# A change to a kernel

A Trainium2 kernel in raw Bass. Each change is traced through the code before it is run; then its result is given, and at the end why.

## The inputs

From the reference program:

~~~python
kernel_name = 'mk_conv_seq_d1_conv_nhwc512_ba675f'
_drawn_inputs = setup_inputs
def setup_inputs(seed: int = 0):
    np.random.seed(seed)
    _w = jnp.asarray
    def _rec_inputs():
        import jax
        import jax.numpy as jnp
        _gk = jax.random.key(seed)
        x = 7.22e-05 + 1 * jax.random.normal(jax.random.fold_in(_gk, 1), (16, 32, 32, 512), jnp.float32)
        return x
    x = _rec_inputs()
    def _L0_conv_setup():
        import jax, jax.numpy as jnp
        import numpy as np
        GROUPS = 32
        EPS = 1e-05
        HEAD_DIM = 64
        def group_norm(x, gamma, beta):
            B, L, C = x.shape
            g = x.reshape(B, L, GROUPS, C // GROUPS)
            mean = g.mean(axis=(1, 3), keepdims=True)
            var = g.var(axis=(1, 3), keepdims=True)
            g = (g - mean) * jax.lax.rsqrt(var + EPS)
            return g.reshape(B, L, C) * gamma + beta
        key = jax.random.key(seed)
        ks = jax.random.split(key, 4)
        B, H, W, C = (16, 32, 32, 512)
        x = jax.random.normal(ks[0], (B, H, W, C), dtype=jnp.float32)
        timesteps = jax.random.randint(ks[1], (B,), 0, 1000)
        gamma = jnp.ones((C,), jnp.float32)
        beta = jnp.zeros((C,), jnp.float32)
        w_qkv = jax.random.normal(ks[2], (C, 3 * C), dtype=jnp.float32) * (1.0 / np.sqrt(C))
        b_qkv = jnp.zeros((3 * C,), jnp.float32)
        w_out = jax.random.normal(ks[3], (C, C), dtype=jnp.float32) * (1.0 / np.sqrt(C))
        b_out = jnp.zeros((C,), jnp.float32)
        return {'x': x, 'timesteps': timesteps, 'gamma': gamma, 'beta': beta, 'w_qkv': w_qkv, 'b_qkv': b_qkv, 'w_out': w_out, 'b_out': b_out}
    _L0_conv_all = _L0_conv_setup()
    _L0_conv_in = {k: v for k, v in _L0_conv_all.items() if k in ('timesteps', 'gamma', 'beta', 'w_qkv', 'b_qkv', 'w_out', 'b_out', )}
    del _L0_conv_all
    return {
        "x": x,
        "L0_conv_timesteps": _L0_conv_in["timesteps"],
        "L0_conv_gamma": _L0_conv_in["gamma"],
        "L0_conv_beta": _L0_conv_in["beta"],
        "L0_conv_w_qkv": _L0_conv_in["w_qkv"],
        "L0_conv_b_qkv": _L0_conv_in["b_qkv"],
        "L0_conv_w_out": _L0_conv_in["w_out"],
        "L0_conv_b_out": _L0_conv_in["b_out"],
    }
def setup_inputs(seed=0):
    import zlib
    import numpy as np
    out = dict(_drawn_inputs(seed))
    spreads = {'L0_conv_gamma': (1.0, 0.2),
     'L0_conv_beta': (0.0, 0.1),
     'L0_conv_b_qkv': (0.0, 0.1),
     'L0_conv_b_out': (0.0, 0.1)}
    factors = {}
    for name, (base, spread) in spreads.items():
        noise = np.random.default_rng([zlib.crc32(name.encode()), seed]).standard_normal(out[name].shape)
        drawn = base * np.exp(spread * noise) if base else spread * noise
        out[name] = jnp.asarray(drawn.astype(out[name].dtype))
    for name, factor in factors.items():
        out[name] = (out[name] * factor).astype(out[name].dtype)
    return out
~~~

## The kernel

This version passes the check below. Parts that the changes do not touch are left out, as marked.

~~~python
from contextlib import ExitStack
import concourse.bass as bass
from concourse import mybir
F32 = mybir.dt.float32
F32R = mybir.dt.float32r
ALU = mybir.AluOpType
ACT = mybir.ActivationFunctionType
AX_X = mybir.AxisListType.X
P = 128
BATCH, HH, WW, C = 16, 32, 32, 512
L = HH * WW
D = 64
NH = C // D
NPAIR = NH // 2
CT = C // P
TT = L // P
HALF = 512
NHALF = L // HALF
GROUPS = 32
GC = C // GROUPS
EPS = 1e-5
SCALE = 1.0 / 8.0
STEPS = NH * TT
LAG = 2
NSLOT = 4
NRES = 4
QK_ITEMS = 2 * NHALF
def schedule(prepare_next):
    ahead = [[] for _ in range(STEPS + 1)]
    behind = [[] for _ in range(STEPS + 1)]
    def project(pair, steps):
        for i in range(QK_ITEMS):
            job = (pair, i // NHALF, i % NHALF)
            a, b = steps[2 * i:2 * i + 2]
            ahead[a] += [("qk_part", *job, 0), ("qk_part", *job, 1)]
            ahead[b] += [("qk_part", *job, 2), ("qk", *job)]
    def maxima(h, steps):
        for qt, s in enumerate(steps):
            ahead[s].insert(0, ("max", h, qt, 0))
            (behind if s < STEPS else ahead)[s].append(("max", h, qt, 1))
    for pair in range(1, NPAIR):
        end = 16 * pair - 10
        project(pair, [max(0, s) for s in (end - 8, end - 7, end - 5, end - 4, end - 3, end - 2, end - 1, end)])
    for h in range(1, NH):
        at = 8 * (h - 1) - 1
        maxima(h, [max(0, at), max(0, at + 1), at + 2, at + 3, at + 4, at + 5, at + 6, at + 6])
        ahead[at + 7].append(("max_row", h))
    for h in range(NH - 1):
        ahead[8 * h + 10].append(("denominator", h))
        ahead[8 * h + 11].append(("reciprocal_row", h))
    tail = ahead[STEPS]
    if prepare_next:
        for tt in range(TT):
            ahead[39 + tt].append(("x", tt))
        ahead[47].append(("group_mean",))
        ahead[48].append(("group_var",))
        project(0, range(50, 58))
        maxima(0, [58, 59, 60, 61, 62, 63, 63, 63])
        tail += [("v", 0), ("v", 1), ("max_row", 0), ("v", 2), ("denominator", NH - 1), ("v", 3)]
        tail += [("reciprocal_row", NH - 1)] + [("v", tt) for tt in range(4, TT)]
    else:
        tail += [("denominator", NH - 1), ("reciprocal_row", NH - 1)]
    tail += [("out", tt) for tt in range(TT)]
    return ahead, behind
def first_schedule():
    jobs = [("x", tt) for tt in range(TT)] + [("group_mean",), ("group_var",)]
    for i in range(QK_ITEMS):
        job = (0, i // NHALF, i % NHALF)
        jobs += [("qk_part", *job, ct) for ct in range(CT - 1)] + [("qk", *job)]
    jobs += [("max", 0, qt, half) for qt in range(TT) for half in range(NHALF)]
    return [jobs + [("max_row", 0)] + [("v", tt) for tt in range(TT)]], [[]]
class Jobs:
    def __init__(self, schedule, alternate):
        self.ahead, self.behind = schedule
        self.bank, self.no, self.total = {}, {}, [0, 0]
        for a, b in zip(self.ahead, self.behind):
            for job in (j for j in a + b if j[0] != "qk_part"):
                if alternate:
                    bank = len(self.no) % 2
                elif job[0] in ("v", "out"):
                    bank = job[1] % 2
                else:
                    bank = 0 if job[0] == "qk" else 1
                self.bank[job], self.no[job] = bank, self.total[bank]
                self.total[bank] += 1
FIRST = Jobs(first_schedule(), True)
LOOP = Jobs(schedule(True), False)
LAST = Jobs(schedule(False), False)
class Body:
    def __init__(self, b, prepares, jobs, loops):
        self.b = b
        self.prepares = prepares
        self.jobs, self.loops = jobs, loops
    def bank(self, job):
        return self.jobs.bank[("qk", *job[1:4]) if job[0] == "qk_part" else job]
    def before(self, bank):
        return 0 if self.loops is None else self.loops * LOOP.total[bank] + FIRST.total[bank]
    def free(self, job):
        return self.before(self.bank(job)) + self.jobs.no[job]
    def done(self, job):
        return self.before(self.bank(job)) + (self.jobs.no[job] + 1)
def build(nc, x, gamma, beta, w_qkv, b_qkv, w_out, b_out, out):
    x_flat = x.rearrange("b h w c -> (b h w c)")
    out_flat = out.rearrange("b h w c -> (b h w c)")
    with ExitStack() as ctx:
        def sb(name, shape, dt=F32):
            return ctx.enter_context(nc.sbuf_tensor(name, shape, dt))
        def ps(name, shape):
            return ctx.enter_context(nc.psum_tensor(name, shape, F32))
        def sem(name):
            return ctx.enter_context(nc.semaphore(name))
# ... lines 112 to 123 left out
        xn = sb("xn", [P, CT, L])
        bn = sb("bn", [P, CT, NHALF, 6])
        carrier = sb("carrier", [P, 1])
        chan = sb("chan", [P, CT, 2])
# ... lines 128 to 133 left out
        mul = sb("mul", [P, CT])
        off = sb("off", [P, CT])
# ... lines 136 to 149 left out
        recip_t = sb("recip_t", [TT, P])
        side = sb("side", [P, L])
        o_cat = sb("o_cat", [P, NPAIR, L])
        recip_dram = nc.dram_tensor("recip_dram", [TT, P], F32, kind="Internal").ap()
        def res(tt):
            return prob[:, (tt % NRES) // 2, (tt % 2) * HALF:(tt % 2 + 1) * HALF]
        scores = ps("scores", [P, 2, L])
        pv = ps("pv", [P, L])
        spare = ps("spare", [P, 2, HALF])
# ... lines 159 to 162 left out
        s_stat = sem("s_stat")
        s_rstd = sem("s_rstd")
        s_xn = sem("s_xn")
        s_filled = [sem(f"s_filled{i}") for i in range(2)]
        s_taken = [sem(f"s_taken{i}") for i in range(2)]
# ... lines 168 to 171 left out
        s_rowmax = sem("s_rowmax")
        s_shift = sem("s_shift")
        s_scores = sem("s_scores")
        s_exp = sem("s_exp")
        s_hi = sem("s_hi")
        s_lo = sem("s_lo")
        s_sum = sem("s_sum")
        s_pv = sem("s_pv")
        s_o_low = sem("s_o_low")
        s_o = sem("s_o")
        s_recip_row = sem("s_recip_row")
        s_recip_all = sem("s_recip_all")
        s_o_norm = sem("s_o_norm")
        s_res = [sem(f"s_res{i}") for i in range(NRES)]
        s_res_bias = sem("s_res_bias")
        s_store = [sem(f"s_store{i}") for i in range(NRES)]
        NLOAD = 16 * (2 * CT + 2 + 2 * 2 + 2)
        NCONST = 4
        NSTAT = 7
        NSUM = TT - 1
        first = Body(None, 0, FIRST, None)
        last = Body(BATCH - 1, None, LAST, BATCH - 1)
        def looped(b):
            return Body(b, b + 1, LOOP, b)
        def half(i):
            return slice(i * HALF, (i + 1) * HALF)
        def tile(i):
            return slice(i * P, (i + 1) * P)
        def tokens(dram, start):
            return dram[bass.ds(start, P * C)].rearrange("(p c) -> p c", c=C)
        def image_of(body, h):
            return body.prepares if h == 0 else body.b
        block = ctx.enter_context(nc.Block())
        @block.sync
        def _(sp):
            def early(value):
                return value if isinstance(value, int) else sp.snap(value)
            def start_of(n, tt):
                return early(n * (L * C) + tt * P * C)
# ... lines 211 to 225 left out
            def recip_rows(body, job):
                h = job[1]
                rows = slice(D * (h % 2), D * (h % 2) + D)
                sp.wait_ge(s_taken[body.bank(job)], body.done(job))
                sp.dma_start(recip_dram[:, :], recip_t[:, :]).then_inc(s_recip_row, 16)
                sp.wait_ge(s_recip_row, body.b * (16 * NH) + 16 * (h + 1))
                sp.dma_start(side[rows, :],
                             recip_dram.rearrange("(a t) p -> a (t p)", a=1).broadcast_to([D, L])
                             ).then_inc(s_recip_all, 16)
            def load_res(body, tt):
                b = body.b
                start = start_of(b, tt)
# ... lines 238 to 290 left out
        def _(pe):
            def project(job, bank, ct):
                pair, which, i = job[1:4]
                return pe.matmul(bank, wqkv[:, ct, which * C + pair * P:which * C + (pair + 1) * P],
                                 xn[:, ct, half(i)], start=(ct == 0), stop=(ct == CT - 1), skip_group_check=True)
            def do(body, job):
                kind = job[0]
                if kind == "qk_part":
                    whole = ("qk", *job[1:4])
                    bank = spare[:, body.bank(whole), :]
                    if job[4] == 0:
# ... lines 302 to 329 left out
                elif kind == "max":
                    _, h, qt, i = job
                    if h % 2 == 0 and qt == 0 and i == 0:
                        made = [("qk", h // 2, which, j) for which in range(2) for j in range(NHALF)]
                        other = [j for j in made if body.bank(j) != body.bank(job)]
                        if other:
                            pe.wait_ge(s_taken[body.bank(other[-1])], body.done(other[-1]))
                    mm = pe.matmul(bank, q_twin[:, h % NSLOT, tile(qt)], k_stack[:, h % NSLOT, half(i)],
                                   start=True, stop=True)
                elif kind == "max_row":
                    h = job[1]
                    pe.wait_ge(s_rowmax, image_of(body, h) * NH + (h + 1))
                    mm = pe.transpose(bank[0:TT, 0:P], mrow[:, :], ident[:, :])
                elif kind == "denominator":
                    h = job[1]
# ... lines 345 to 361 left out
            def step_scores(b, s):
                h, kt = s // TT, s % TT
                slot = h % NSLOT
                if kt == 0:
                    pe.wait_ge(s_shift, b * (16 * NH) + 16 * (h + 1))
                pe.wait_ge(s_exp, b * STEPS + max(s - 1, 0))
                for i in range(NHALF):
                    pe.matmul(scores[:, s % 2, half(i)], k_stack[:, slot, tile(kt)], q_twin[:, slot, half(i)],
                              start=True, stop=False)
                for i in range(NHALF):
                    mm = pe.matmul(scores[:, s % 2, half(i)], k_aug[:, slot, tile(kt)], q_aug[:, slot, half(i)],
                                   start=False, stop=True)
                mm.then_inc(s_scores, 1)
            def step_pv(b, s):
                h, kt = s // TT, s % TT
                if kt == 0:
                    pe.wait_ge(s_o, b * NH + h)
                v = v_stack[:, kt, h // 2, 2 * (h % 2):2 * (h % 2) + 2, :].rearrange("p a d -> p (a d)")
                pe.wait_ge(s_hi, b * STEPS + (s + 1))
                for i in range(NHALF):
                    pe.matmul(pv[:, half(i)], v, prob_hi[:, s % 2, half(i)], start=(kt == 0), stop=False)
                pe.wait_ge(s_lo, b * STEPS + (s + 1))
                for i in range(NHALF):
                    mm = pe.matmul(pv[:, half(i)], v, prob_lo[:, s % 2, half(i)], start=False,
                                   stop=(kt == TT - 1))
                mm.then_inc(s_pv, 1)
            def run(body):
                for bank in range(2):
                    pe.wait_ge(s_taken[bank], body.before(bank))
                for s, (ahead, behind) in enumerate(zip(body.jobs.ahead, body.jobs.behind)):
                    if s < STEPS:
                        step_scores(body.b, s)
                    for n, job in enumerate(ahead):
                        if s == STEPS and n < LAG:
                            step_pv(body.b, s - LAG + n)
                        do(body, job)
                    if LAG <= s < STEPS:
                        step_pv(body.b, s - LAG)
                    for job in behind:
                        do(body, job)
# ... lines 402 to 414 left out
        def _(act):
            def do(body, job):
                kind = job[0]
                bank = spare[:, body.bank(job), :]
                taken = s_taken[body.bank(job)]
                if kind in ("x", "qk", "v", "max_row", "reciprocal_row"):
                    act.wait_ge(s_filled[body.bank(job)], body.done(job))
                if kind == "x":
                    act.activation(xn[:, :, tile(job[1])], bank.rearrange("p (t c) -> p t c", t=CT), ACT.Copy
                                   ).then_inc(taken, 1)
                if kind == "qk":
                    _, pair, which, i = job
                    for e in range(2):
                        slot = (2 * pair + e) % NSLOT
                        rows = slice(D * e, D * e + D)
                        for to in ((q_twin[0:D, slot, half(i)], q_twin[D:P, slot, half(i)]),
                                   (k_stack[0:D, slot, half(i)], k_aug[0:D, slot, half(i)]))[which]:
                            hi = act.activation(to, bank[rows, :], ACT.Identity, bias=bqk[rows, which, pair:pair + 1])
                    hi.then_inc(s_qk_hi, 1)
                if kind == "v":
                    act.activation(v_stack[:, job[1], :, 0::3, :],
                                   bank.rearrange("p (a e d) -> p a e d", e=2, d=D), ACT.Copy).then_inc(s_v_hi, 1)
                if kind == "max_row":
                    h = job[1]
                    if body is not first:
                        act.wait_ge(s_shift, image_of(body, h) * (16 * NH) + 16 * h)
                    act.activation(neg_max[:, :], bank[0:TT, 0:P], ACT.Copy, scale=-1.0).then_inc(taken, 1)
                if kind == "reciprocal_row":
                    act.wait_ge(s_recip_row, body.b * (16 * NH) + 16 * job[1])
                    act.activation(recip_t[:, :], bank[0:TT, 0:P], ACT.Copy).then_inc(taken, 1)
            def step_exp(b, s):
                act.wait_ge(s_scores, b * STEPS + (s + 1))
                if s < 2:
                    for i in range(NRES):
                        act.wait_ge(s_store[i], b * 32)
                else:
                    h, kt = (s - 2) // TT, (s - 2) % TT
                    act.wait_ge(s_lo, b * STEPS + (s - 1))
                    act.wait_ge(s_sum, b * (NH * NSUM) + NSUM * h + max(kt, 1))
                act.activation(prob[:, s % 2, :], scores[:, s % 2, :], ACT.Exp, scale=SCALE).then_inc(s_exp, 1)
            def step_hi(b, s):
                act.wait_ge(s_exp, b * STEPS + (s + 1))
                act.wait_ge(s_pv, b * STEPS + max(s - 1, 0))
                act.activation(prob_hi[:, s % 2, :], prob[:, s % 2, :], ACT.Copy).then_inc(s_hi, 1)
            def take_o_low(b, h):
                act.wait_ge(s_pv, b * STEPS + TT * (h + 1))
                act.wait_ge(s_o_norm, b * NH + max(h - 1, 0))
                to, frm = D * (h % 2), D * (1 - h % 2)
                act.activation(side[to:to + D, :], pv[frm:frm + D, :], ACT.Copy).then_inc(s_o_low, 1)
            def run(body):
                for s, (ahead, behind) in enumerate(zip(body.jobs.ahead, body.jobs.behind)):
                    if s < STEPS:
                        step_exp(body.b, s)
                    else:
                        take_o_low(body.b, NH - 1)
                    for job in ahead:
                        do(body, job)
                    if s < STEPS:
                        if s > TT and (s - LAG + 1) % TT == 0:
                            take_o_low(body.b, (s - LAG + 1) // TT - 1)
                        step_hi(body.b, s)
                    for job in behind:
                        do(body, job)
            act.wait_ge(s_load, NLOAD)
            for job in FIRST.ahead[0]:
                do(first, job)
            with act.Fori(0, BATCH - 1) as b:
# ... lines 482 to 484 left out
        def _(dve):
            def do(body, job):
                kind, n = job[0], body.prepares
                bank = spare[:, body.bank(job), :]
                taken = s_taken[body.bank(job)]
                if kind in ("group_mean", "group_var", "max", "denominator", "out"):
                    dve.wait_ge(s_filled[body.bank(job)], body.done(job))
                if kind == "x" and job[1] == TT - 1:
                    for tt in (TT - 2, TT - 1):
                        dve.wait_ge(s_taken[body.bank(("x", tt))], body.done(("x", tt)))
                    for ct in range(CT):
                        for i in range(NHALF):
                            a = dve.bn_stats(bn[:, ct, i, :], xn[:, ct, half(i)])
                    a.then_inc(s_stat, 1)
                    dve.wait_ge(s_stat, n * NSTAT + 1)
                    dve.memset(carrier[:, :], 0.0)
                    for ct in range(CT):
                        a = dve.bn_aggr(chan[:, ct, :], bn[:, ct, :, :])
                    a.then_inc(s_stat, 1)
                if kind == "group_mean":
                    dve.tensor_copy(grp[:, :, :].rearrange("p t s -> p (t s)"), bank[:, 0:2 * CT]).then_inc(taken, 1)
                    dve.wait_ge(taken, body.done(job))
                    dve.tensor_tensor(dev[:, :], chan[:, :, 0], grp[:, :, 0], ALU.subtract).then_inc(s_stat, 1)
                    dve.wait_ge(s_stat, n * NSTAT + 3)
                    dve.tensor_tensor(dev2[:, :], dev[:, :], dev[:, :], ALU.mult).then_inc(s_stat, 1)
                if kind == "group_var":
# ... lines 511 to 515 left out
                    dve.tensor_tensor(moff[:, :], grp[:, :, 0], mul[:, :], ALU.mult).then_inc(s_stat, 1)
                    dve.wait_ge(s_stat, n * NSTAT + 6)
                    dve.tensor_tensor(off[:, :], beta_c[:, :], moff[:, :], ALU.subtract).then_inc(s_stat, 1)
                    dve.wait_ge(s_stat, n * NSTAT + 7)
                    for ct in range(CT):
                        dve.tensor_scalar(xn[:, ct, :], xn[:, ct, :], mul[:, ct:ct + 1], off[:, ct:ct + 1],
                                          ALU.mult, ALU.add).then_inc(s_xn, 1)
                if kind == "qk":
                    _, pair, which, i = job
                    before = image_of(body, pair) * (NPAIR * QK_ITEMS)
                    dve.wait_ge(s_qk_hi, before + (QK_ITEMS * pair + which * NHALF + i + 1))
                    for e in range(2):
                        slot = (2 * pair + e) % NSLOT
# ... lines 529 to 538 left out
                                      v_stack[:, tt, :, 0::3, :], ALU.subtract).then_inc(taken, 1)
                if kind == "max":
                    _, h, qt, i = job
                    dve.tensor_reduce(mx[:, qt, i:i + 1], bank, AX_X, ALU.max).then_inc(taken, 1)
                    if qt == TT - 1 and i == NHALF - 1:
                        for j in range(NHALF):
                            end = ("max", h, qt, j)
                            dve.wait_ge(s_taken[body.bank(end)], body.done(end))
                        dve.tensor_tensor(mrow[:, :], mx[:, :, 0], mx[:, :, 1], ALU.max).then_inc(s_rowmax, 1)
                if kind == "denominator":
                    dve.reciprocal(recip[:, :], bank[:, 0:TT]).then_inc(taken, 1)
# ... lines 550 to 552 left out
                    dve.tensor_tensor(res(tt), bank, res(tt), ALU.add).then_inc(taken, 1)
            def step_lo(b, s):
                dve.wait_ge(s_hi, b * STEPS + (s + 1))
                dve.wait_ge(s_pv, b * STEPS + max(s - 1, 0))
                dve.tensor_tensor(prob_lo[:, s % 2, :], prob[:, s % 2, :], prob_hi[:, s % 2, :], ALU.subtract
                                  ).then_inc(s_lo, 1)
            def add_o(b, h):
                rows = slice(D * (h % 2), D * (h % 2) + D)
                dve.wait_ge(s_o_low, b * NH + (h + 1))
                dve.tensor_tensor(o_cat[rows, h // 2, :], pv[rows, :], side[rows, :], ALU.add).then_inc(s_o, 1)
            def run(body):
                for s, (ahead, behind) in enumerate(zip(body.jobs.ahead, body.jobs.behind)):
                    if s == STEPS:
                        add_o(body.b, NH - 1)
                    for job in ahead + behind:
                        do(body, job)
                    if s < STEPS:
                        if s > TT and (s - LAG + 1) % TT == 0:
                            add_o(body.b, (s - LAG + 1) // TT - 1)
                        step_lo(body.b, s)
            dve.memset(ones[:, :], 1.0).then_inc(s_const, 1)
            dve.memset(k_aug[D:D + 1, :, :].bitcast(F32), 1.0).then_inc(s_const, 1)
            dve.memset(side[:, half(1)], 1.0).then_inc(s_bias, 1)
            dve.wait_ge(s_load, NLOAD)
            dve.wait_ge(s_bias, 1)
# ... lines 578 to 588 left out
        def _(pool):
            def do(body, s, job):
                kind, b = job[0], body.b
                if kind == "group_var":
                    pool.wait_ge(s_taken[body.bank(job)], body.done(job))
                    pool.tensor_tensor(rstd[:, :], gvar[:, :], power[:, :], ALU.pow).then_inc(s_rstd, 1)
                if kind == "reciprocal_row":
                    h = job[1]
                    rows = slice(D * (h % 2), D * (h % 2) + D)
                    pool.wait_ge(s_sum, b * (NH * NSUM) + NSUM * (s // TT) + s % TT)
                    pool.wait_ge(s_o, b * NH + (h + 1))
                    pool.wait_ge(s_recip_all, b * (16 * NH) + 16 * (h + 1))
                    pool.tensor_tensor(o_cat[rows, h // 2, :], o_cat[rows, h // 2, :], side[rows, :], ALU.mult
                                       ).then_inc(s_o_norm, 1)
                    pool.wait_ge(s_o_norm, b * NH + (h + 1))
                if kind == "out":
                    tt = job[1]
                    pool.wait_ge(s_res[tt % NRES], b * 32 + 16 * (tt // NRES + 1))
                    pool.tensor_tensor(res(tt), res(tt), bias_all[:, :], ALU.add).then_inc(s_res_bias, 1)
            def step_sum(b, s):
                h, kt = s // TT, s % TT
                total = key_sum[:, h % 2, :]
                pool.wait_ge(s_exp, b * STEPS + (s + 1))
                if kt == 1:
                    if h >= 2:
                        pool.wait_ge(s_recip_row, b * (16 * NH) + 16 * (h - 1))
                    pool.tensor_tensor(total, prob[:, 0, :], prob[:, 1, :], ALU.add).then_inc(s_sum, 1)
                else:
                    pool.wait_ge(s_sum, b * (NH * NSUM) + NSUM * h + (kt - 1))
                    pool.tensor_tensor(total, total, prob[:, s % 2, :], ALU.add).then_inc(s_sum, 1)
            def run(body):
                for s, (ahead, behind) in enumerate(zip(body.jobs.ahead, body.jobs.behind)):
                    if s < STEPS and s % TT:
                        step_sum(body.b, s)
                    for job in ahead + behind:
                        do(body, s, job)
            pool.memset(ident[:, :], 0.0).then_inc(s_build, 1)
            pool.memset(group[:, :], 1.0 / GC).then_inc(s_build, 1)
            pool.memset(power[:, :], -0.5).then_inc(s_build, 1)
            pool.wait_ge(s_build, 3)
            pool.affine_select(out=ident[:, :], in_=ident[:, :], compare_op=ALU.not_equal, fill=1.0, base=0,
                               pattern=[[-1, P]], channel_multiplier=1).then_inc(s_const, 1)
            blocks = group[:, :].rearrange("p (g c) -> p g c", c=GC)
            pool.affine_select(out=blocks, in_=blocks, compare_op=ALU.is_ge, fill=0.0, base=0,
                               pattern=[[-GC, P // GC], [0, GC]], channel_multiplier=1).then_inc(s_build, 1)
            pool.wait_ge(s_build, 4)
            pool.affine_select(out=blocks, in_=blocks, compare_op=ALU.is_ge, fill=0.0, base=GC - 1,
                               pattern=[[GC, P // GC], [0, GC]], channel_multiplier=-1).then_inc(s_const, 1)
            pool.wait_ge(s_bias, 6)
            for job in FIRST.ahead[0]:
                do(first, 0, job)
            with pool.Fori(0, BATCH - 1) as b:
                run(looped(b))
            run(last)
_INS = {"x": "x", "L0_conv_gamma": "gamma", "L0_conv_beta": "beta", "L0_conv_w_qkv": "w_qkv",
        "L0_conv_b_qkv": "b_qkv", "L0_conv_w_out": "w_out", "L0_conv_b_out": "b_out"}
def kernel(**inputs):
# ... lines 646 to 650 left out
    for name, arg in _INS.items():
        a = np.ascontiguousarray(inputs[name])
        arrays[f"in_{arg}"] = a
        args[arg] = nc.dram_tensor(f"in_{arg}", a.shape, mybir.dt.from_np(a.dtype), kind="ExternalInput").ap()
    out = nc.dram_tensor("out_0", (BATCH, HH, WW, C), F32, kind="ExternalOutput").ap()
# ... lines 656 to 659 left out
~~~

## The check

Each version is built for the chip and then run in the instruction-level simulator with its race detector on. The run must end, and the outputs must be finite and agree with the reference within bounds. A version can fail by a data race, a semaphore race, a deadlock, NaN or inf, wrong values, a read of memory that it has not written, or a refusal by the build. The simulator fills memory that was never written with NaN and refuses most reads of bytes that still belong to an earlier tile.

## Change 1, to the kernel above

~~~diff
--- before.py
+++ after.py
@@ -25,67 +25,106 @@
 NSLOT = 4
 NRES = 4
 QK_ITEMS = 2 * NHALF
+PV_COST, PART_COST = 0.9, 0.86
+COST = {"x": 0.5, "group_mean": 0.1, "group_var": 0.1, "qk": 0.86, "v": 3.5, "max": 0.2, "max_row": 0.2,
+        "denominator": 1.8, "reciprocal_row": 0.2, "out": 3.5}
+READ = {"x": 0.8, "group_mean": 0.3, "group_var": 0.3, "qk": 3.5, "v": 1.5, "max": 0.8, "max_row": 0.4,
+        "denominator": 0.4, "reciprocal_row": 0.4, "out": 0.8}
+NO_BANK = ("qk_part", "statistics", "normalize")
+def of_next(job):
+    kind, n = job[0], job[1]
+    return kind in ("qk", "qk_part") and (n == 0 or job[1:4] in EARLY) or kind in ("max", "max_row") and n < 2
+EARLY = [(1, 0, 0)]
+def whole_qk(job):
+    return [("qk_part", *job, ct) for ct in range(CT - 1)] + [("qk", *job)]
 def schedule(prepare_next):
     ahead = [[] for _ in range(STEPS + 1)]
     behind = [[] for _ in range(STEPS + 1)]
-    def project(pair, steps):
-        for i in range(QK_ITEMS):
-            job = (pair, i // NHALF, i % NHALF)
-            a, b = steps[2 * i:2 * i + 2]
-            ahead[a] += [("qk_part", *job, 0), ("qk_part", *job, 1)]
-            ahead[b] += [("qk_part", *job, 2), ("qk", *job)]
+    def project(jobs, start):
+        for i, job in enumerate(jobs):
+            entries = whole_qk(job)
+            behind[start + 2 * i] += entries[:2]
+            behind[start + 2 * i + 1] += entries[2:]
     def maxima(h, steps):
         for qt, s in enumerate(steps):
-            ahead[s].insert(0, ("max", h, qt, 0))
-            (behind if s < STEPS else ahead)[s].append(("max", h, qt, 1))
+            ahead[s].append(("max", h, qt, 0))
+            behind[s].append(("max", h, qt, 1))
+    def qk_jobs(pair):
+        return [(pair, i // NHALF, i % NHALF) for i in range(QK_ITEMS)]
     for pair in range(1, NPAIR):
-        end = 16 * pair - 10
-        project(pair, [max(0, s) for s in (end - 8, end - 7, end - 5, end - 4, end - 3, end - 2, end - 1, end)])
-    for h in range(1, NH):
-        at = 8 * (h - 1) - 1
-        maxima(h, [max(0, at), max(0, at + 1), at + 2, at + 3, at + 4, at + 5, at + 6, at + 6])
-        ahead[at + 7].append(("max_row", h))
+        jobs = [job for job in qk_jobs(pair) if job not in EARLY]
+        project(jobs, 0 if pair == 1 else 16 * pair - 18)
+    if prepare_next:
+        for tt in range(TT):
+            behind[38 + tt].append(("x", tt))
+        for i in range(CT):
+            behind[38 + TT // 2 + i].append(("statistics", i, 0))
+        for i in range(CT):
+            behind[38 + TT + i // 2].append(("statistics", i, 1))
+        behind[48].append(("group_mean",))
+        behind[49].append(("group_var",))
+        for i in range(CT):
+            behind[50 + i // 2].append(("normalize", i))
+        project(qk_jobs(0), 51)
+        maxima(0, range(59, 64))
+    for h in range(2, NH):
+        at = 8 * (h - 1) - 2
+        maxima(h, range(at, at + 8))
+        behind[at + 8].append(("max_row", h))
     for h in range(NH - 1):
-        ahead[8 * h + 10].append(("denominator", h))
-        ahead[8 * h + 11].append(("reciprocal_row", h))
+        behind[8 * h + 9].append(("denominator", h))
+        behind[8 * h + 10].append(("reciprocal_row", h))
     tail = ahead[STEPS]
     if prepare_next:
+        max0 = [("max", 0, qt, i) for qt in range(5, TT) for i in range(NHALF)]
+        max1 = [("max", 1, qt, i) for qt in range(TT) for i in range(NHALF)]
+        tail += [("v", 0), *max0[:2], ("v", 1), ("denominator", NH - 1), *max0[2:4], ("v", 2)]
+        tail += [("reciprocal_row", NH - 1), *max0[4:], *whole_qk(EARLY[0]), ("max_row", 0)]
         for tt in range(TT):
-            ahead[39 + tt].append(("x", tt))
-        ahead[47].append(("group_mean",))
-        ahead[48].append(("group_var",))
-        project(0, range(50, 58))
-        maxima(0, [58, 59, 60, 61, 62, 63, 63, 63])
-        tail += [("v", 0), ("v", 1), ("max_row", 0), ("v", 2), ("denominator", NH - 1), ("v", 3)]
-        tail += [("reciprocal_row", NH - 1)] + [("v", tt) for tt in range(4, TT)]
+            tail += [("out", tt), *max1[2 * tt:2 * tt + 2]]
+        tail += [("v", 3), ("max_row", 1)] + [("v", tt) for tt in range(4, TT)]
     else:
-        tail += [("denominator", NH - 1), ("reciprocal_row", NH - 1)]
-    tail += [("out", tt) for tt in range(TT)]
+        tail += [("denominator", NH - 1), ("reciprocal_row", NH - 1)] + [("out", tt) for tt in range(TT)]
     return ahead, behind
 def first_schedule():
-    jobs = [("x", tt) for tt in range(TT)] + [("group_mean",), ("group_var",)]
+    jobs = [("x", tt) for tt in range(TT)] + [("statistics", ct, i) for i in range(NHALF) for ct in range(CT)]
+    jobs += [("group_mean",), ("group_var",)] + [("normalize", ct) for ct in range(CT)]
     for i in range(QK_ITEMS):
-        job = (0, i // NHALF, i % NHALF)
-        jobs += [("qk_part", *job, ct) for ct in range(CT - 1)] + [("qk", *job)]
-    jobs += [("max", 0, qt, half) for qt in range(TT) for half in range(NHALF)]
-    return [jobs + [("max_row", 0)] + [("v", tt) for tt in range(TT)]], [[]]
+        jobs += whole_qk((0, i // NHALF, i % NHALF))
+    jobs += [("max", 0, qt, half) for qt in range(TT) for half in range(NHALF)] + [("max_row", 0)]
+    for job in EARLY:
+        jobs += whole_qk(job)
+    jobs += [("max", 1, qt, half) for qt in range(TT) for half in range(NHALF)] + [("max_row", 1)]
+    return [jobs + [("v", tt) for tt in range(TT)]], [[]]
 class Jobs:
-    def __init__(self, schedule, alternate):
+    def __init__(self, schedule):
         self.ahead, self.behind = schedule
         self.bank, self.no, self.total = {}, {}, [0, 0]
+        now, free, held = 0.0, [0.0, 0.0], None
         for a, b in zip(self.ahead, self.behind):
-            for job in (j for j in a + b if j[0] != "qk_part"):
-                if alternate:
-                    bank = len(self.no) % 2
-                elif job[0] in ("v", "out"):
-                    bank = job[1] % 2
-                else:
-                    bank = 0 if job[0] == "qk" else 1
-                self.bank[job], self.no[job] = bank, self.total[bank]
-                self.total[bank] += 1
-FIRST = Jobs(first_schedule(), True)
-LOOP = Jobs(schedule(True), False)
-LAST = Jobs(schedule(False), False)
+            now += PV_COST
+            for n, job in enumerate(a + b):
+                if n == len(a):
+                    now += PV_COST
+                part = job[0] == "qk_part"
+                whole = ("qk", *job[1:4]) if part else job
+                if job[0] in NO_BANK and not part:
+                    continue
+                if whole not in self.bank:
+                    bank = 0 if free[0] <= free[1] else 1
+                    if held is not None:
+                        bank = 1 - held
+                    self.bank[whole], self.no[whole] = bank, self.total[bank]
+                    self.total[bank] += 1
+                bank = self.bank[whole]
+                now = max(now, free[bank]) + (PART_COST if part else COST[job[0]])
+                if job[0] in ("qk", "qk_part"):
+                    held = bank if part else None
+                if not part:
+                    free[bank] = now + READ[job[0]]
+FIRST = Jobs(first_schedule())
+LOOP = Jobs(schedule(True))
+LAST = Jobs(schedule(False))
 class Body:
     def __init__(self, b, prepares, jobs, loops):
         self.b = b
@@ -150,7 +189,7 @@
         recip_t = sb("recip_t", [TT, P])
         side = sb("side", [P, L])
         o_cat = sb("o_cat", [P, NPAIR, L])
-        recip_dram = nc.dram_tensor("recip_dram", [TT, P], F32, kind="Internal").ap()
+        recip_dram = nc.dram_tensor("recip_dram", [2, TT, P], F32, kind="Internal").ap()
         def res(tt):
             return prob[:, (tt % NRES) // 2, (tt % 2) * HALF:(tt % 2 + 1) * HALF]
         scores = ps("scores", [P, 2, L])
@@ -180,7 +219,7 @@
         s_o_low = sem("s_o_low")
         s_o = sem("s_o")
         s_recip_row = sem("s_recip_row")
-        s_recip_all = sem("s_recip_all")
+        s_recip_all = [sem(f"s_recip_all{i}") for i in range(2)]
         s_o_norm = sem("s_o_norm")
         s_res = [sem(f"s_res{i}") for i in range(NRES)]
         s_res_bias = sem("s_res_bias")
@@ -199,8 +238,13 @@
             return slice(i * P, (i + 1) * P)
         def tokens(dram, start):
             return dram[bass.ds(start, P * C)].rearrange("(p c) -> p c", c=C)
-        def image_of(body, h):
-            return body.prepares if h == 0 else body.b
+        def image_of(body, job):
+            return body.prepares if of_next(job) else body.b
+        def last_of_banks(body, jobs):
+            return [[job for job in jobs if body.bank(job) == i][-1] for i in range(2)
+                    if any(body.bank(job) == i for job in jobs)]
+        def divided_at(s):
+            return s // TT - 2 if s % TT == 0 and s >= 2 * TT else None
         block = ctx.enter_context(nc.Block())
         @block.sync
         def _(sp):
@@ -227,11 +271,11 @@
                 h = job[1]
                 rows = slice(D * (h % 2), D * (h % 2) + D)
                 sp.wait_ge(s_taken[body.bank(job)], body.done(job))
-                sp.dma_start(recip_dram[:, :], recip_t[:, :]).then_inc(s_recip_row, 16)
+                sp.dma_start(recip_dram[h % 2, :, :], recip_t[:, :]).then_inc(s_recip_row, 16)
                 sp.wait_ge(s_recip_row, body.b * (16 * NH) + 16 * (h + 1))
                 sp.dma_start(side[rows, :],
-                             recip_dram.rearrange("(a t) p -> a (t p)", a=1).broadcast_to([D, L])
-                             ).then_inc(s_recip_all, 16)
+                             recip_dram[h % 2, :, :].rearrange("(a t) p -> a (t p)", a=1).broadcast_to([D, L])
+                             ).then_inc(s_recip_all[h % 2], 16)
             def load_res(body, tt):
                 b = body.b
                 start = start_of(b, tt)
@@ -295,6 +339,8 @@
                                  xn[:, ct, half(i)], start=(ct == 0), stop=(ct == CT - 1), skip_group_check=True)
             def do(body, job):
                 kind = job[0]
+                if kind in ("statistics", "normalize"):
+                    return
                 if kind == "qk_part":
                     whole = ("qk", *job[1:4])
                     bank = spare[:, body.bank(whole), :]
@@ -330,7 +376,8 @@
                 elif kind == "max":
                     _, h, qt, i = job
                     if h % 2 == 0 and qt == 0 and i == 0:
-                        made = [("qk", h // 2, which, j) for which in range(2) for j in range(NHALF)]
+                        made = [("qk", h // 2, which, j) for which in range(2) for j in range(NHALF)
+                                if (h // 2, which, j) not in EARLY]
                         other = [j for j in made if body.bank(j) != body.bank(job)]
                         if other:
                             pe.wait_ge(s_taken[body.bank(other[-1])], body.done(other[-1]))
@@ -338,7 +385,7 @@
                                    start=True, stop=True)
                 elif kind == "max_row":
                     h = job[1]
-                    pe.wait_ge(s_rowmax, image_of(body, h) * NH + (h + 1))
+                    pe.wait_ge(s_rowmax, image_of(body, job) * NH + (h + 1))
                     mm = pe.transpose(bank[0:TT, 0:P], mrow[:, :], ident[:, :])
                 elif kind == "denominator":
                     h = job[1]
@@ -364,7 +411,8 @@
                 slot = h % NSLOT
                 if kt == 0:
                     pe.wait_ge(s_shift, b * (16 * NH) + 16 * (h + 1))
-                pe.wait_ge(s_exp, b * STEPS + max(s - 1, 0))
+                if s >= 2:
+                    pe.wait_ge(s_exp, b * STEPS + (s - 1))
                 for i in range(NHALF):
                     pe.matmul(scores[:, s % 2, half(i)], k_stack[:, slot, tile(kt)], q_twin[:, slot, half(i)],
                               start=True, stop=False)
@@ -374,7 +422,7 @@
                 mm.then_inc(s_scores, 1)
             def step_pv(b, s):
                 h, kt = s // TT, s % TT
-                if kt == 0:
+                if kt == 0 and h > 0:
                     pe.wait_ge(s_o, b * NH + h)
                 v = v_stack[:, kt, h // 2, 2 * (h % 2):2 * (h % 2) + 2, :].rearrange("p a d -> p (a d)")
                 pe.wait_ge(s_hi, b * STEPS + (s + 1))
@@ -391,6 +439,8 @@
                 for s, (ahead, behind) in enumerate(zip(body.jobs.ahead, body.jobs.behind)):
                     if s < STEPS:
                         step_scores(body.b, s)
+                    if s == STEPS:
+                        pe.wait_ge(s_exp, body.b * STEPS + STEPS)
                     for n, job in enumerate(ahead):
                         if s == STEPS and n < LAG:
                             step_pv(body.b, s - LAG + n)
@@ -415,6 +465,8 @@
         def _(act):
             def do(body, job):
                 kind = job[0]
+                if kind in NO_BANK:
+                    return
                 bank = spare[:, body.bank(job), :]
                 taken = s_taken[body.bank(job)]
                 if kind in ("x", "qk", "v", "max_row", "reciprocal_row"):
@@ -436,45 +488,45 @@
                                    bank.rearrange("p (a e d) -> p a e d", e=2, d=D), ACT.Copy).then_inc(s_v_hi, 1)
                 if kind == "max_row":
                     h = job[1]
-                    if body is not first:
-                        act.wait_ge(s_shift, image_of(body, h) * (16 * NH) + 16 * h)
+                    if not (body is first and h == 0):
+                        act.wait_ge(s_shift, image_of(body, job) * (16 * NH) + 16 * h)
                     act.activation(neg_max[:, :], bank[0:TT, 0:P], ACT.Copy, scale=-1.0).then_inc(taken, 1)
                 if kind == "reciprocal_row":
-                    act.wait_ge(s_recip_row, body.b * (16 * NH) + 16 * job[1])
+                    if job[1] > 0:
+                        act.wait_ge(s_recip_row, body.b * (16 * NH) + 16 * job[1])
                     act.activation(recip_t[:, :], bank[0:TT, 0:P], ACT.Copy).then_inc(taken, 1)
             def step_exp(b, s):
                 act.wait_ge(s_scores, b * STEPS + (s + 1))
-                if s < 2:
-                    for i in range(NRES):
-                        act.wait_ge(s_store[i], b * 32)
-                else:
+                if s >= 2:
                     h, kt = (s - 2) // TT, (s - 2) % TT
                     act.wait_ge(s_lo, b * STEPS + (s - 1))
                     act.wait_ge(s_sum, b * (NH * NSUM) + NSUM * h + max(kt, 1))
                 act.activation(prob[:, s % 2, :], scores[:, s % 2, :], ACT.Exp, scale=SCALE).then_inc(s_exp, 1)
             def step_hi(b, s):
                 act.wait_ge(s_exp, b * STEPS + (s + 1))
-                act.wait_ge(s_pv, b * STEPS + max(s - 1, 0))
+                if s >= 2:
+                    act.wait_ge(s_pv, b * STEPS + (s - 1))
                 act.activation(prob_hi[:, s % 2, :], prob[:, s % 2, :], ACT.Copy).then_inc(s_hi, 1)
             def take_o_low(b, h):
                 act.wait_ge(s_pv, b * STEPS + TT * (h + 1))
-                act.wait_ge(s_o_norm, b * NH + max(h - 1, 0))
+                if h >= 2:
+                    act.wait_ge(s_o_norm, b * NH + (h - 1))
                 to, frm = D * (h % 2), D * (1 - h % 2)
                 act.activation(side[to:to + D, :], pv[frm:frm + D, :], ACT.Copy).then_inc(s_o_low, 1)
             def run(body):
                 for s, (ahead, behind) in enumerate(zip(body.jobs.ahead, body.jobs.behind)):
                     if s < STEPS:
                         step_exp(body.b, s)
-                    else:
-                        take_o_low(body.b, NH - 1)
-                    for job in ahead:
-                        do(body, job)
-                    if s < STEPS:
                         if s > TT and (s - LAG + 1) % TT == 0:
                             take_o_low(body.b, (s - LAG + 1) // TT - 1)
                         step_hi(body.b, s)
-                    for job in behind:
+                    else:
+                        take_o_low(body.b, NH - 1)
+                    for job in ahead + behind:
                         do(body, job)
+                if body is not last:
+                    for i in range(NRES):
+                        act.wait_ge(s_store[i], body.b * 32 + 32)
             act.wait_ge(s_load, NLOAD)
             for job in FIRST.ahead[0]:
                 do(first, job)
@@ -485,22 +537,25 @@
         def _(dve):
             def do(body, job):
                 kind, n = job[0], body.prepares
-                bank = spare[:, body.bank(job), :]
-                taken = s_taken[body.bank(job)]
+                if kind not in NO_BANK:
+                    bank = spare[:, body.bank(job), :]
+                    taken = s_taken[body.bank(job)]
                 if kind in ("group_mean", "group_var", "max", "denominator", "out"):
                     dve.wait_ge(s_filled[body.bank(job)], body.done(job))
-                if kind == "x" and job[1] == TT - 1:
-                    for tt in (TT - 2, TT - 1):
-                        dve.wait_ge(s_taken[body.bank(("x", tt))], body.done(("x", tt)))
-                    for ct in range(CT):
-                        for i in range(NHALF):
-                            a = dve.bn_stats(bn[:, ct, i, :], xn[:, ct, half(i)])
-                    a.then_inc(s_stat, 1)
-                    dve.wait_ge(s_stat, n * NSTAT + 1)
-                    dve.memset(carrier[:, :], 0.0)
-                    for ct in range(CT):
-                        a = dve.bn_aggr(chan[:, ct, :], bn[:, ct, :, :])
-                    a.then_inc(s_stat, 1)
+                if kind == "statistics":
+                    _, ct, i = job
+                    if ct == 0:
+                        tiles = [("x", tt) for tt in range(i * TT // 2, (i + 1) * TT // 2)]
+                        for x_job in last_of_banks(body, tiles):
+                            dve.wait_ge(s_taken[body.bank(x_job)], body.done(x_job))
+                    a = dve.bn_stats(bn[:, ct, i, :], xn[:, ct, half(i)])
+                    if ct == CT - 1 and i == NHALF - 1:
+                        a.then_inc(s_stat, 1)
+                        dve.wait_ge(s_stat, n * NSTAT + 1)
+                        dve.memset(carrier[:, :], 0.0)
+                        for j in range(CT):
+                            a = dve.bn_aggr(chan[:, j, :], bn[:, j, :, :])
+                        a.then_inc(s_stat, 1)
                 if kind == "group_mean":
                     dve.tensor_copy(grp[:, :, :].rearrange("p t s -> p (t s)"), bank[:, 0:2 * CT]).then_inc(taken, 1)
                     dve.wait_ge(taken, body.done(job))
@@ -516,13 +571,15 @@
                     dve.tensor_tensor(moff[:, :], grp[:, :, 0], mul[:, :], ALU.mult).then_inc(s_stat, 1)
                     dve.wait_ge(s_stat, n * NSTAT + 6)
                     dve.tensor_tensor(off[:, :], beta_c[:, :], moff[:, :], ALU.subtract).then_inc(s_stat, 1)
-                    dve.wait_ge(s_stat, n * NSTAT + 7)
-                    for ct in range(CT):
-                        dve.tensor_scalar(xn[:, ct, :], xn[:, ct, :], mul[:, ct:ct + 1], off[:, ct:ct + 1],
-                                          ALU.mult, ALU.add).then_inc(s_xn, 1)
+                if kind == "normalize":
+                    ct = job[1]
+                    if ct == 0:
+                        dve.wait_ge(s_stat, n * NSTAT + 7)
+                    dve.tensor_scalar(xn[:, ct, :], xn[:, ct, :], mul[:, ct:ct + 1], off[:, ct:ct + 1],
+                                      ALU.mult, ALU.add).then_inc(s_xn, 1)
                 if kind == "qk":
                     _, pair, which, i = job
-                    before = image_of(body, pair) * (NPAIR * QK_ITEMS)
+                    before = image_of(body, job) * (NPAIR * QK_ITEMS)
                     dve.wait_ge(s_qk_hi, before + (QK_ITEMS * pair + which * NHALF + i + 1))
                     for e in range(2):
                         slot = (2 * pair + e) % NSLOT
@@ -539,10 +596,12 @@
                                       v_stack[:, tt, :, 0::3, :], ALU.subtract).then_inc(taken, 1)
                 if kind == "max":
                     _, h, qt, i = job
+                    if qt == 0 and i == 0 and not (body is first and h == 0):
+                        dve.wait_ge(s_rowmax, image_of(body, job) * NH + h)
                     dve.tensor_reduce(mx[:, qt, i:i + 1], bank, AX_X, ALU.max).then_inc(taken, 1)
                     if qt == TT - 1 and i == NHALF - 1:
-                        for j in range(NHALF):
-                            end = ("max", h, qt, j)
+                        for end in last_of_banks(body, [("max", h, j // NHALF, j % NHALF)
+                                                        for j in range(TT * NHALF)]):
                             dve.wait_ge(s_taken[body.bank(end)], body.done(end))
                         dve.tensor_tensor(mrow[:, :], mx[:, :, 0], mx[:, :, 1], ALU.max).then_inc(s_rowmax, 1)
                 if kind == "denominator":
@@ -553,7 +612,8 @@
                     dve.tensor_tensor(res(tt), bank, res(tt), ALU.add).then_inc(taken, 1)
             def step_lo(b, s):
                 dve.wait_ge(s_hi, b * STEPS + (s + 1))
-                dve.wait_ge(s_pv, b * STEPS + max(s - 1, 0))
+                if s >= 2:
+                    dve.wait_ge(s_pv, b * STEPS + (s - 1))
                 dve.tensor_tensor(prob_lo[:, s % 2, :], prob[:, s % 2, :], prob_hi[:, s % 2, :], ALU.subtract
                                   ).then_inc(s_lo, 1)
             def add_o(b, h):
@@ -564,12 +624,14 @@
                 for s, (ahead, behind) in enumerate(zip(body.jobs.ahead, body.jobs.behind)):
                     if s == STEPS:
                         add_o(body.b, NH - 1)
-                    for job in ahead + behind:
+                    for job in ahead:
                         do(body, job)
                     if s < STEPS:
                         if s > TT and (s - LAG + 1) % TT == 0:
                             add_o(body.b, (s - LAG + 1) // TT - 1)
                         step_lo(body.b, s)
+                    for job in behind:
+                        do(body, job)
             dve.memset(ones[:, :], 1.0).then_inc(s_const, 1)
             dve.memset(k_aug[D:D + 1, :, :].bitcast(F32), 1.0).then_inc(s_const, 1)
             dve.memset(side[:, half(1)], 1.0).then_inc(s_bias, 1)
@@ -592,19 +654,20 @@
                 if kind == "group_var":
                     pool.wait_ge(s_taken[body.bank(job)], body.done(job))
                     pool.tensor_tensor(rstd[:, :], gvar[:, :], power[:, :], ALU.pow).then_inc(s_rstd, 1)
-                if kind == "reciprocal_row":
-                    h = job[1]
-                    rows = slice(D * (h % 2), D * (h % 2) + D)
-                    pool.wait_ge(s_sum, b * (NH * NSUM) + NSUM * (s // TT) + s % TT)
-                    pool.wait_ge(s_o, b * NH + (h + 1))
-                    pool.wait_ge(s_recip_all, b * (16 * NH) + 16 * (h + 1))
-                    pool.tensor_tensor(o_cat[rows, h // 2, :], o_cat[rows, h // 2, :], side[rows, :], ALU.mult
-                                       ).then_inc(s_o_norm, 1)
-                    pool.wait_ge(s_o_norm, b * NH + (h + 1))
+                if kind == "reciprocal_row" and job[1] == NH - 1:
+                    divide(b, s, NH - 1)
                 if kind == "out":
                     tt = job[1]
                     pool.wait_ge(s_res[tt % NRES], b * 32 + 16 * (tt // NRES + 1))
                     pool.tensor_tensor(res(tt), res(tt), bias_all[:, :], ALU.add).then_inc(s_res_bias, 1)
+            def divide(b, s, h):
+                rows = slice(D * (h % 2), D * (h % 2) + D)
+                pool.wait_ge(s_sum, b * (NH * NSUM) + NSUM * (s // TT) + s % TT)
+                pool.wait_ge(s_o, b * NH + (h + 1))
+                pool.wait_ge(s_recip_all[h % 2], b * (8 * NH) + 16 * (h // 2 + 1))
+                pool.tensor_tensor(o_cat[rows, h // 2, :], o_cat[rows, h // 2, :], side[rows, :], ALU.mult
+                                   ).then_inc(s_o_norm, 1)
+                pool.wait_ge(s_o_norm, b * NH + (h + 1))
             def step_sum(b, s):
                 h, kt = s // TT, s % TT
                 total = key_sum[:, h % 2, :]
@@ -620,6 +683,8 @@
                 for s, (ahead, behind) in enumerate(zip(body.jobs.ahead, body.jobs.behind)):
                     if s < STEPS and s % TT:
                         step_sum(body.b, s)
+                    if divided_at(s) is not None:
+                        divide(body.b, s, divided_at(s))
                     for job in ahead + behind:
                         do(body, s, job)
             pool.memset(ident[:, :], 0.0).then_inc(s_build, 1)
~~~

### Trace

1. Hunks in order.
- Schedule: most jobs move from `ahead` to `behind`. `statistics` and `normalize` are new kinds. Head 1's maxima and `qk (1,0,0)` of the next image join the tail.
- `Jobs`: `spare` banks come from a cost model with `held`.
- `recip_dram` becomes `[2, TT, P]`, and `s_recip_all` becomes two semaphores.
- `image_of` takes a job. `last_of_banks` and `divided_at` are new.
- PE: the `max` wait list, `s_exp`, `s_o`.
- ACT: `s_store` moves to the body end; the waits on `s_pv`, `s_o_norm` and `s_recip_row` become conditional; jobs run after `step_hi`.
- DVE: statistics and normalization are split, an `s_rowmax` wait is added, and `step_lo` precedes `behind`.
- Pool: `divide` moves to steps 16, 24, ..., 64.

2. Bank assignment. Could a job land between two parts of one accumulation in the same bank? `project` puts parts 0 and 1 in `behind[s]` and part 2 plus `qk` in `behind[s+1]`. Between them stand, for example, `denominator 6` in `behind[57]` and a max in `ahead[s+1]`. While `held` is set, `bank = 1 - held`. Projections are appended before the other entries of a step, so `qk` comes first in `behind[s+1]` and resets `held`. Numbers are given per bank in PE order, and `before` uses the totals of FIRST and LOOP. The accumulation keeps its bank.

3. Slots and `xn`. Pair 2 starts at 14 and its first `qk` is in `behind[15]`, after `step_scores(15)`, the last reader of slots 0 and 1. Pair 3 runs 30..37, its first `qk` in `behind[31]` following head 3's last step. Pair 0 of the next image runs 51..58, after head 5 ended at 47. `(1,0,0)` writes half 0 of slots 2 and 3 in the tail, after step 63. ACT writes only after `s_filled`; the Trainium skill's TensorE page says matmuls complete in program order, so the older readers are done. `x 0` is in `behind[38]`, after pair 3's last `qk` in `behind[37]`; the `v` jobs read `xn` before the next body's step 38.

4. Maxima. Head 2 uses steps 6..13, and pair 1 finishes in `behind[5]`. Head 4 starts at 22, pair 2 ends at 21. Head 7 uses 46..53, its row is in `behind[54]`, and scores need it at 56. Head 0 takes qt 0..4 at 59..63 and qt 5..7 in the tail. PE's wait omits `(1,0,0)` for head 2, but both banks were waited for at the body start, so the early projection is complete.

5. Counts. Per image `s_qk_hi` rises by 16. FIRST gives 4 for pair 0 and then 5 for `(1,0,0)`; the wait is 4 + 0 + 0 + 1 = 5. `(1,0,1)` waits for `b*16 + 6`. `s_rowmax`: head 0 of image n waits for `n*8`, head 1 for `n*8 + 1`, head 2 for `b*8 + 2`. ACT's `neg_max` wait for head 1 is `n*128 + 16`, met by head 0's shift, so the shift DMAs stay one at a time from ACT's side. In LAST no `of_next` job exists, so `prepares = None` is not multiplied.

6. Can `mrow` or `mx` be overwritten early? `max_row h` sits in `behind[at+8]`, while head h+1's first max is in `ahead[at+8]`. Only its qt 7 end writes `mrow`, seven steps later, after DVE has seen PE fills behind the transpose. `mx` is guarded by the new `s_rowmax` wait. The final merge waits for the last max in each bank, covering all 16 columns.

7. `recip_dram` and its semaphores. Head 0's row is in `behind[10]`, head 1's in `behind[18]`, while `divide(0)` is at 16. Could head 2's DMA fill head 0's count? `take_o_low(2)` at 25 waits for `s_o_norm >= b*8 + 1`, and ACT's row 2 comes at 26. `divide(0)` has therefore consumed `s_recip_all[0]` first, and the old DRAM half has been read. Last trip: `b*64 + 16*(7//2 + 1)` = `b*64 + 64`, equal to four DMAs of 16. `divided_at(64)` is 6, and the job divides 7; nothing is skipped.

8. `side`. The DMA for head h overwrites rows that `add_o(h)` reads. `add_o(0)` runs on DVE at step 9 before `denominator 0` in `behind[9]`. DVE is a strict FIFO by the TensorE page, and the path goes on through `taken`, the transpose and ACT. `take_o_low` for h = 0 and 1 loses its wait; ACT has passed all `s_store` waits of the previous image, and a store follows `out`, which needs the divided `o_cat`.

9. Other removed waits at a body start. PE scores: PE waits for `s_exp` at 64 in each tail. `prob_hi`: ACT waited for all 64 pv steps in `take_o_low(7)`. `prob_lo`: DVE waited for `s_o_low`, which follows them. `pv`: PE waits for `s_taken` of DVE tail jobs issued after `add_o(7)`. `prob`: two stores per slot give `b*32 + 32` before the next exp. `recip_t`: the stores also follow row 7's DMA. Each dropped wait has another one in its place.

10. Statistics. `statistics i=0` is in 42..45, with x 0..3 finished in `behind[41]`; `i=1` is in 46 and 47, with x 7 in 45. The waits take the last x in each bank. `s_stat` still rises by 1, then 2, before `group_mean`. `normalize` 0,1 are in 50 and 2,3 in 51, ahead of the parts there in DVE order. Of PE, DVE needs only what PE issued before `behind[51]`, such as step 51's scores, so PE cannot hold it up.

11. Deadlock. At step 9 ACT waits for pv(7) before its jobs. PE's ahead job waits only for occupants from step 8 or earlier. `behind` jobs come after pv(s-2), which is all that `step_hi(s)` and `step_lo(s)` need. In the tail `step_pv(63)` is issued at n = 1, before any bank filled in the tail must be reused. Pool's `divide(5)` at 56 precedes `take_o_low(7)`. SP meets `max_row 0` before the outs, so ACT's `max_row 1` is served. No cycle appears.

12. Left out: SP's `run`, `shift_row`, `load_x`, `load_res` and `store`, and some PE branches. Whether SP walks `behind` and how it names the image cannot be read.

13. Weighing. No printed line gives a fault. The riskiest new access is the split `recip_dram`/`side` traffic, with division delayed to step 8h+16; it is closed by `act.wait_ge(s_o_norm, b * NH + (h - 1))` and the parity semaphores. The forecast is a pass, the unseen SP loop being the main doubt.

Verdict before the run: it passes the check (chance of passing: 83 in 100).

### Result

The version passed the check.

## Why change 1 passed

A near version failed with a data race:

~~~text
RaceCondition: Single-core race (core 0)
WRITE(recip_dram) without proper synchronization with prior op READ(recip_dram) that updates s_recip_all to 112, but this WRITE only waited on s_recip_all >= 96. Both are SDMA packets (numbered per (queue, engine) ring, over the whole run, in the order their producers registered them): prior is packets on HWDGE queue of SP (qSPDynamicHW) engines 0,1,2,3,4,5,6,7,8,9,10,11,12,13,14,15 (#53 on engine 0); current is packets on HWDGE queue of SP (qSPDynamicHW) engines 0,1,2,3,4,5,6,7 (#58 on engine 0): the two DMAs spray these bytes over their engines differently (or the simulator does not know whi [cut]
[cut]
~~~

From that version to this one:

~~~diff
--- before.py
+++ after.py
@@ -190,5 +190,5 @@
         side = sb("side", [P, L])
         o_cat = sb("o_cat", [P, NPAIR, L])
-        recip_dram = nc.dram_tensor("recip_dram", [TT, P], F32, kind="Internal").ap()
+        recip_dram = nc.dram_tensor("recip_dram", [2, TT, P], F32, kind="Internal").ap()
         def res(tt):
             return prob[:, (tt % NRES) // 2, (tt % 2) * HALF:(tt % 2 + 1) * HALF]
@@ -220,5 +220,5 @@
         s_o = sem("s_o")
         s_recip_row = sem("s_recip_row")
-        s_recip_all = sem("s_recip_all")
+        s_recip_all = [sem(f"s_recip_all{i}") for i in range(2)]
         s_o_norm = sem("s_o_norm")
         s_res = [sem(f"s_res{i}") for i in range(NRES)]
@@ -272,9 +272,9 @@
                 rows = slice(D * (h % 2), D * (h % 2) + D)
                 sp.wait_ge(s_taken[body.bank(job)], body.done(job))
-                sp.dma_start(recip_dram[:, :], recip_t[:, :]).then_inc(s_recip_row, 16)
+                sp.dma_start(recip_dram[h % 2, :, :], recip_t[:, :]).then_inc(s_recip_row, 16)
                 sp.wait_ge(s_recip_row, body.b * (16 * NH) + 16 * (h + 1))
                 sp.dma_start(side[rows, :],
-                             recip_dram.rearrange("(a t) p -> a (t p)", a=1).broadcast_to([D, L])
-                             ).then_inc(s_recip_all, 16)
+                             recip_dram[h % 2, :, :].rearrange("(a t) p -> a (t p)", a=1).broadcast_to([D, L])
+                             ).then_inc(s_recip_all[h % 2], 16)
             def load_res(body, tt):
                 b = body.b
@@ -665,5 +665,5 @@
                 pool.wait_ge(s_sum, b * (NH * NSUM) + NSUM * (s // TT) + s % TT)
                 pool.wait_ge(s_o, b * NH + (h + 1))
-                pool.wait_ge(s_recip_all, b * (16 * NH) + 16 * (h + 1))
+                pool.wait_ge(s_recip_all[h % 2], b * (8 * NH) + 16 * (h // 2 + 1))
                 pool.tensor_tensor(o_cat[rows, h // 2, :], o_cat[rows, h // 2, :], side[rows, :], ALU.mult
                                    ).then_inc(s_o_norm, 1)
~~~

The easiest place to break is head 7's write of `recip_dram`. Division now lags: Pool runs `divide(6)` only at step 64, after `step_sum(63)`, so nothing that leads to row 7 waits for it. ACT's `take_o_low(7)` waits for `s_o_norm >= b*8 + 6`, and this proves `divide(5)` and the reads of heads 0 to 5.

In the near version this gives the message's numbers for image 0. Head 6's read raises `s_recip_all` to 112, and head 7's write is ordered only after 96. Earlier heads are covered: `step_exp(8h+10)` waits for the sum of step 8h+9, which Pool issues after `divide(h-1)` at 8h+8. No such step follows head 7.

Here `recip_dram[h % 2, :, :]` gives head 7 half 1, last read by head 5. The same `s_o_norm` wait covers that read. Reads 6 and 7 may now be in flight together, so the two semaphores keep each count to one DMA at a time. A split buffer with one shared semaphore is not run.

In the kernel before the change, `divide(6)` sat at `reciprocal_row` in `ahead[59]`, before the last sums of head 7. `step_exp(63)` waits for the sum of step 61, which Pool issued after that division, and ACT's row 7 comes later. The deciding rule comes from the message and agrees with the DMA page: when two DMAs spray the shared bytes over their engines differently, their common queue does not order them, and the later one needs a wait from which the earlier one's completion follows.

On a chip. No chip run of this version is shown, and a pass in the simulator leaves that open.

The trace in hindsight. The forecast was right. Step 7 decided it, with the wait of `take_o_low` on `s_o_norm` and the final count `b*64 + 64`. It worked head 2 and did not single out head 7, the only head with no later `step_exp` to order it.

Step 2's two examples belong to different projections. With s = 57, where `denominator 6` stands, `ahead[58]` is empty: head 7's maxima end at 53 and head 0's start at 59. With s = 14, `ahead[15]` does hold a max of head 3. Step 2 is false where it says that projections are appended before the other entries of a step: in `behind[51]`, `normalize` 2 and 3 come first, as step 10 says. They take no bank, and part 2 and `qk` still come first in each `behind[s+1]`, so the `held` argument stands.

Step 8's "needs the divided `o_cat`" and step 9's "the stores also follow row 7's DMA" rest on left-out lines. The pass settles the doubt of step 12 about SP's `run` for the simulator.

To carry over. When a consumer that used to order buffer reuse is delayed, check the last item of the loop separately: later steps may order every earlier reuse, while the final one may be left unordered; a second buffer, with its own DMA semaphore, or a wait can cure that.
